# A change to a kernel

A Trainium2 kernel in Tile. Each change is traced through the code before it is run; then its result is given, and at the end why.

## The inputs

From the reference program:

~~~python
kernel_name = 'mk_conv_seq_d2_conv_nhwc256_26ab40'
~~~

The reference program's inputs, by name, type and shape:

~~~text
x: float32 [4, 64, 64, 256]
L0_conv_wq: float32 [256, 32]
L0_conv_bq: float32 [32]
L0_conv_wk: float32 [256, 32]
L0_conv_bk: float32 [32]
L0_conv_wv: float32 [256, 256]
L0_conv_bv: float32 [256]
L0_conv_gamma: float32 []
L1_conv_ln1_g: float32 [256]
L1_conv_ln1_b: float32 [256]
L1_conv_dw_w: float32 [3, 3, 1, 256]
L1_conv_dw_b: float32 [256]
L1_conv_dwln_g: float32 [256]
L1_conv_dwln_b: float32 [256]
L1_conv_off_w: float32 [256, 288]
L1_conv_off_b: float32 [288]
L1_conv_mask_w: float32 [256, 144]
L1_conv_mask_b: float32 [144]
L1_conv_inproj_w: float32 [256, 256]
L1_conv_inproj_b: float32 [256]
L1_conv_outproj_w: float32 [256, 256]
L1_conv_outproj_b: float32 [256]
L1_conv_ln2_g: float32 [256]
L1_conv_ln2_b: float32 [256]
L1_conv_fc1_w: float32 [256, 1024]
L1_conv_fc1_b: float32 [1024]
L1_conv_fc2_w: float32 [1024, 256]
L1_conv_fc2_b: float32 [256]
~~~

## The kernel

This version passes the check below. Parts that the changes do not touch are left out, as marked.

~~~python
from contextlib import ExitStack
import concourse.bass as bass
import concourse.tile as tile
from concourse import mybir
from concourse.masks import make_identity
from concourse._compat import with_exitstack
F32 = mybir.dt.float32
I32 = mybir.dt.int32
AF = mybir.ActivationFunctionType
ALU = mybir.AluOpType
AX = mybir.AxisListType
@with_exitstack
def tile_attention_dcnv3_block(
    ctx: ExitStack,
# ... lines 15 to 20 left out
):
    nc = tc.nc
    B, H, W, C = x.shape
    N = H * W
    P = 128
    NT = N // P
    NU = N // 256
    CQ = wq.shape[1]
    G, KP = 16, 9
    GC = C // G
    S = G * KP
    NOM = 3 * S
    HID = fc1_w.shape[1]
    NH = HID // P
    WP = W + 4
    WIN = 5
# ... lines 37 to 39 left out
    const = ctx.enter_context(tc.tile_pool(name="const", bufs=1))
    dram = ctx.enter_context(tc.tile_pool(name="dram", bufs=1, space=bass.MemoryType.DRAM))
    p2 = ctx.enter_context(tc.tile_pool(name="p2", bufs=2))
    p3 = ctx.enter_context(tc.tile_pool(name="p3", bufs=3))
    sm = ctx.enter_context(tc.tile_pool(name="sm", bufs=4))
    gp = ctx.enter_context(tc.tile_pool(name="gp", bufs=1))
    ps = ctx.enter_context(tc.tile_pool(name="ps", bufs=2, space=bass.MemoryType.PSUM))
    p1 = ctx.enter_context(tc.tile_pool(name="p1", bufs=1))
    main = ctx.enter_context(ExitStack())
    kv = main.enter_context(tc.tile_pool(name="kv", bufs=1))
    p8 = main.enter_context(tc.tile_pool(name="p8", bufs=8))
    win = main.enter_context(tc.tile_pool(name="win", bufs=6))
    ps_e = main.enter_context(tc.tile_pool(name="ps_e", bufs=1, space=bass.MemoryType.PSUM))
    ps_a = main.enter_context(tc.tile_pool(name="ps_a", bufs=1, space=bass.MemoryType.PSUM))
    ident = const.tile([P, P], F32, name="ident")
    make_identity(nc, ident)
    every = const.tile([P, P], F32, name="every")
    nc.vector.memset(every, 1.0)
    minus_half = const.tile([P, 2], F32, name="minus_half")
    nc.vector.memset(minus_half, -0.5)
    loads = []
    def loaded(t, src, now=False):
        if now:
            nc.scalar.dma_start(t, src)
        else:
            loads.append(lambda: nc.scalar.dma_start(t, src))
    def weight(src, name, now=False):
        t = const.tile([P, src.shape[0] // P, src.shape[1]], F32, name=name)
        loaded(t, src.rearrange("(k p) m -> p k m", p=P), now)
        return t
    def bcast(src, n, name, now=False):
        t = const.tile([P, n], F32, name=name)
        loaded(t, src.partition_broadcast(P), now)
        return t
    def per_channel(src, name, p=P):
# ... lines 75 to 81 stand in the diff
    for odd in range(2):
        t = const.tile([P, C // P, 4, CQ], F32, name=f"wkq{odd}")
        v = const.tile([P, 1], F32, name=f"bkq{odd}")
        for r in range(4):
            i = (r // 2 + odd) % 2
            nc.vector.tensor_copy(t[:, :, r, :], raw[:, :, i, :])
            nc.scalar.dma_start(v[r * CQ : (r + 1) * CQ, :], (bk, bq)[i].rearrange("(p o) -> p o", o=1))
        wkq.append(t.rearrange("p k r m -> p k (r m)"))
        bkq.append(v)
    wv_s = weight(wv, "wv_s", True)
    bv_s = bcast(bv, C, "bv_s", True)
    gamma_s = bcast(gamma, 1, "gamma_s")
    g1, b1 = per_channel(ln1_g, "g1"), per_channel(ln1_b, "b1")
    inw = weight(inproj_w, "inw")
    inb = bcast(inproj_b, C, "inb")
    dw = const.tile([P, C // P, KP], F32, name="dw")
    for k in range(C // P):
        loaded(dw[:, k, :], dw_w[:, :, 0, k * P : (k + 1) * P].rearrange("i j p -> p (i j)"))
# ... lines 100 to 107 left out
    om_w = const.tile([P, C // P, NOM], F32, name="om_w")
    om_b = const.tile([P, NOM], F32, name="om_b")
    def ordered(dst, offs, masks):
        nc.vector.tensor_copy(
            dst[:, : 2 * S].rearrange("p (t k g) -> p t k g", t=2, k=KP),
            offs.rearrange("p (g k t) -> p t k g", g=G, k=KP),
        )
        nc.vector.tensor_copy(
            dst[:, 2 * S :].rearrange("p (k g) -> p k g", k=KP),
            masks.rearrange("p (g k) -> p k g", g=G),
        )
    for k in range(C // P):
        raw = p1.tile([P, 2, NOM], F32, tag="om", name=f"raw_{k}")[:, 0, :]
        nc.sync.dma_start(raw[:, : 2 * S], off_w[k * P : (k + 1) * P, :])
        nc.sync.dma_start(raw[:, 2 * S :], mask_w[k * P : (k + 1) * P, :])
        ordered(om_w[:, k, :], raw[:, : 2 * S], raw[:, 2 * S :])
    raw = p1.tile([P, 2, NOM], F32, tag="om", name="raw_b")[:, 0, :]
    nc.sync.dma_start(raw[:, : 2 * S], off_b.partition_broadcast(P))
    nc.sync.dma_start(raw[:, 2 * S :], mask_b.partition_broadcast(P))
    ordered(om_b, raw[:, : 2 * S], raw[:, 2 * S :])
    zeros = p1.tile([P, WIN * C], F32, tag="acc", name="zeros")
    nc.vector.memset(zeros, 0.0)
    xp = dram.tile([B, H + 4, WP, C], F32, name="xp")
    himg = []
    for b in range(B):
        for y in (0, H + 2):
            nc.gpsimd.dma_start(
                xp[b, y : y + 2].rearrange("y w c -> (y w c)").rearrange("(p f) -> p f", p=P),
                zeros[:, : 2 * WP * C // P],
            )
        for w in (0, W + 2):
            nc.gpsimd.dma_start(
                xp[b, 2 : 2 + H, w : w + 2, :].rearrange("y w c -> y (w c)"), zeros[:H, : 2 * C]
            )
        h = dram.tile([P, C // P, H + 2, W], F32, tag=f"himg{b}", name=f"himg{b}")
        for y in (0, H + 1):
            nc.gpsimd.dma_start(h[:, :, y, :], zeros[:, : 2 * W].rearrange("p (k w) -> p k w", k=2))
        himg.append(h)
    hs = gp.tile([P, C // P, 6, WP], F32, name="hs")
    nc.vector.memset(hs, 0.0)
# ... lines 148 to 156 stand in the diff
    V = [kv.tile([P, 2, C + 1], F32, name=f"V{u}") for u in range(NU)]
    for v in V:
        nc.vector.memset(v[:, :, C : C + 1], 1.0)
    qd = dram.tile([B * NU, CQ, 256], F32, name="qd")
    vd = dram.tile([NU, P, 2, C], F32, name="vd")
    rall = gp.tile([P, B * NU, 2], F32, name="rall")
    least = gp.tile([P, 2, G], F32, name="least")
    nc.vector.memset(least, 1.0)
    most_ = gp.tile([P, 2, G], F32, name="most_")
    nc.vector.memset(most_, 1.0)
    def statistics(st, srcs, name):
        n = len(srcs)
        st["mv"] = mv = sm.tile([P, 2, 2], F32, tag="mv", name=f"mv_{name}")
        raw = sm.tile([P, 2, nc.vector.BN_STATS_DIM], F32, tag="st", name=f"st_{name}")
        for i, s in enumerate(srcs):
            nc.vector.bn_stats(raw[:, i, :], s)
        for i in range(n):
            nc.vector.bn_aggr(mv[:, i, :], raw[:, i, :])
        st["r"] = r = sm.tile([P, 2], F32, tag="rstd", name=f"rstd_{name}")
        nc.gpsimd.tensor_scalar(r[:, :n], mv[:, :n, 1], EPS, None, ALU.add)
        nc.gpsimd.tensor_tensor(r[:, :n], r[:, :n], minus_half[:, :n], ALU.pow)
    def shift(st, name, n=2):
        st["nm"] = sm.tile([P, 2], F32, tag="nm", name=f"nm_{name}")
        nc.vector.scalar_tensor_tensor(
            st["nm"][:, :n], st["mv"][:, :n, 0], -1.0, st["r"][:, :n], ALU.mult, ALU.mult
        )
    def normalised(st, srcs, name):
        nm = st["nm"]
        st["xn"] = xn = p1.tile([P, 2, C], F32, tag="xn", name=f"xn_{name}")
        for i, s in enumerate(srcs):
# ... lines 187 to 189 left out
    def scaled(pt, g, b, name, m=256):
        hT = p3.tile([P, C // P, 256], F32, tag="cT", name=f"hT_{name}")
        for k in range(C // P):
            nc.scalar.activation(
                hT[:, k, :m], pt[:, k, :m], AF.Identity, bias=b[:, k : k + 1], scale=g[:, k : k + 1]
            )
        return hT
    idle = const.tile([P, 1], F32, name="idle")
# ... lines 198 to 200 left out
    def rows4(r):
        return slice(r * CQ, (r + 1) * CQ)
    def transposed(src, name, n=2, pool=None, tag="m"):
        pt = (pool or ps).tile([P, C // P, 256], F32, tag=tag, name=f"pt_{name}")
        for k in range(C // P):
            for i in range(n):
                nc.tensor.transpose(
                    pt[:, k, i * P : (i + 1) * P], src[:, i, k * P : (k + 1) * P], ident
                )
        return pt
    T = 60.0
    WHEN = {
        "first": {
            "load": -30.0, "turn": 0.0, "copy": 0.6, "keys": 4.3, "key_bias": 5.4, "values": 5.5,
            "value_bias": 7.4,
        },
        "project": {
            "load": -8.0, "turn": 14.59, "copy": 19.06, "keys": 20.23, "key_bias": 21.3, "values": 24.48,
            "value_bias": 27.18,
        },
        "attention": {
            "load": -20.0, "e0": -5.48, "x0": -3.77, "e1": 1.23, "w0": 3.99, "w1": 6.55, "w2": 8.71,
            "w3": 18.86, "x1": 20.1, "e2": 24.15, "x2": 24.96, "w5": 27.12, "e3": 30.32, "w11": 32.05,
# ... lines 224 to 232 left out
        "front": {
            "inverse": 0.67, "residual": 1.94, "stats": 3.81, "shift": 4.26, "norm": 6.3, "turn": 8.65,
            "scale": 10.32, "project_in": 20.46, "store": 24.02, "keep": 37.44,
        },
        "plan": {
            "load": -32.0, "tap0": -4.53, "tap1": -4.08, "tap2": -1.32, "tap3": -0.19, "tap4": 7.76,
            "row": 12.0, "tap5": 16.0, "tap6": 25.94, "tap7": 25.95, "tap8": 25.98, "turn": 28.86,
# ... lines 240 to 264 left out
    def project(b, u):
        n = f"{b}_{u}"
        first = b == 0
        odd = u % 2
        st = {}
        def load():
            if first:
                xs = p8.tile([P, 2, C], F32, tag="ex", name=f"xs_{n}")
# ... lines 273 to 288 left out
        def key_bias():
            pkq = st["pkq"]
            for i in range(2):
                rows = rows4(2 * odd + i)
# ... lines 293 to 296 left out
            rows = rows4(2 - 2 * odd)
# ... lines 298 to 300 left out
        def values():
            st["pv"] = pv = ps.tile([P, 2, C], F32, tag="m", name=f"pv_{n}")
            for i in range(2):
                for k in range(C // P):
                    nc.tensor.matmul(
                        pv[:, i, :], lhsT=st["xT"][:, k, i * P : (i + 1) * P], rhs=wv_s[:, k, :],
                        start=(k == 0), stop=(k == 1),
                    )
# ... lines 309 to 322 left out
    class Attention:
# ... lines 324 to 331 left out
            self.x = p2.tile([P, 2, C], F32, tag="x1", name=f"x1_{self.n}")
# ... lines 333 to 371 left out
        def exponentials(self, g):
            for r in range(4):
                ex = p8.tile([P, 2, 256], F32, tag="ex", name=f"ex_{self.n}_{g}_{r}")
                nc.scalar.activation(ex, self.es[r], AF.Exp)
                self.ex[g, r] = ex
        def weighted(self, g, r):
# ... lines 378 to 381 left out
            ex = self.ex.pop((g, r))
# ... lines 383 to 398 left out
    def front(att):
        b, u, n = att.b, att.u, att.n
        st = {}
# ... lines 402 to 407 left out
        def residual():
            for i in range(2):
                nc.vector.scalar_tensor_tensor(
                    att.x[:, i, :], att.acc[i][:, :C], st["rg"][:, i : i + 1], att.x[:, i, :],
                    ALU.mult, ALU.add,
# ... lines 413 to 417 left out
        def turn():
            st["pt"] = transposed(st["xn"], f"f_{n}")
        def scale():
            st["hT"] = scaled(st["pt"], g1, b1, f"f{n}")
            for k in range(C // P):
                nc.sync.dma_start(
                    himg[b][:, k, 1 + 4 * u : 5 + 4 * u, :],
                    st["hT"][:, k, :].rearrange("p (r w) -> p r w", w=W),
                )
        def keep():
            nc.vector.tensor_add(att.x, att.x, ob.unsqueeze(1).to_broadcast([P, 2, C]))
            nc.sync.dma_start(x1d_[b * NU + u], att.x)
        def project_in():
            st["pp"] = ps.tile([P, 2, C], F32, tag="m", name=f"pp_{n}")
# ... lines 432 to 437 left out
        def store():
            xq = p1.tile([P, 2, C], F32, tag="xq", name=f"xq_{n}")
            nc.vector.tensor_add(xq, st["pp"], inb.unsqueeze(1).to_broadcast([P, 2, C]))
            for r in range(2):
                nc.sync.dma_start(
                    xp[b, 2 + 4 * u : 6 + 4 * u, 2 : 2 + W, :].rearrange("(q r) w c -> r w q c", r=2)[r],
                    xq[r * W : (r + 1) * W, :, :],
                )
        return {
            "inverse": inverse, "residual": residual, "stats": stats,
            "shift": lambda: shift(st, f"f{n}"), "norm": norm, "turn": turn, "scale": scale,
            "project_in": project_in, "store": store, "keep": keep,
        }
    def plan(b, u, wns, general):
        n = f"{b}_{u}"
        st = {}
        def load(r0, r1):
            for k in range(C // P):
                nc.sync.dma_start(
                    hs[:, k, r0:r1, 2 : 2 + W], himg[b][:, k, 4 * u + r0 : 4 * u + r1, :]
                )
        def tap(j, k):
            if (j, k) == (0, 0):
                st["cv"] = p1.tile([P, C // P, 256], F32, tag="cv", name=f"cv_{n}")
            acc = st["cv"][:, k, :].rearrange("p (r w) -> p r w", w=W)
            src = hs[:, k, j // 3 : j // 3 + 4, 1 + j % 3 : 1 + j % 3 + W]
            if j == 0:
                nc.scalar.activation(
                    acc, src, AF.Identity, bias=dwb[:, k : k + 1], scale=dw[:, k, 0:1]
                )
            else:
                nc.vector.scalar_tensor_tensor(acc, src, dw[:, k, j : j + 1], acc, ALU.mult, ALU.add)
# ... lines 470 to 472 left out
        def turn():
            st["pc"] = ps.tile([P, 2, C], F32, tag="m", name=f"pc_{n}")
            for i in range(2):
                for k in range(C // P):
                    nc.tensor.transpose(
                        st["pc"][:, i, k * P : (k + 1) * P], st["cv"][:, k, i * P : (i + 1) * P], ident
# ... lines 479 to 483 left out
        def turn2():
            st["pt"] = transposed(st["xn"], f"p_{n}")
        def gelu():
            pt = st["pt"]
            st["ge"] = p3.tile([P, C // P, 256], F32, tag="cT", name=f"ge_{n}")
            for k in range(C // P):
                nc.scalar.activation(
                    st["ge"][:, k, :], pt[:, k, :], AF.Gelu, bias=bd[:, k : k + 1], scale=gd[:, k : k + 1]
                )
        def heads(i):
            st["po", i] = ps.tile([P, NOM], F32, tag="m", name=f"po_{n}_{i}")
# ... lines 495 to 499 left out
        def biased(i):
            if i == 0:
                st["om"] = p1.tile([P, 2, NOM], F32, tag="om", name=f"om_{n}")
                st["ml"] = st["om"][:, :, 2 * S :].rearrange("p i (k g) -> p i k g", g=G)
            nc.vector.tensor_add(st["om"][:, i, :], st["po", i], om_b)
        def mask_exp():
            om = st["om"]
            if general:
                mm = sm.tile([P, 2, G], F32, tag="mm", name=f"mm_{n}")
                for i in range(2):
                    ml = st["ml"][:, i]
                    nc.vector.tensor_reduce(mm[:, i, :], ml.rearrange("p k g -> p g k"), AX.X, ALU.max)
                    nc.vector.tensor_sub(ml, ml, mm[:, i].unsqueeze(1).to_broadcast([P, KP, G]))
            nc.scalar.activation(om[:, :, 2 * S :], om[:, :, 2 * S :], AF.Exp)
        def outer_hat(i):
            if i == 0:
                st["hat"] = p1.tile([P, 3, 2, 2, S], F32, tag="hat", name=f"hat_{n}")
            hat = st["hat"]
            xy = st["om"][:, :, : 2 * S].rearrange("p i (t s) -> p i t s", t=2)
            nc.scalar.activation(hat[:, 2 * i], xy, AF.Relu, scale=(-1.0, 1.0)[i])
        def inner_hat():
            hat = st["hat"]
            nc.vector.scalar_tensor_tensor(
                hat[:, 1], hat[:, 0], 1.0, hat[:, 2], ALU.subtract, ALU.subtract, reverse0=True
            )
        def nearer():
            st["am"] = am = p1.tile([P, 2, S], F32, tag="am", name=f"am_{n}")
# ... lines 527 to 532 stand in the diff
                nc.vector.tensor_reduce(
                    ms[:, i, :], st["ml"][:, i].rearrange("p k g -> p g k"), AX.X, ALU.add
                )
        def count():
            far = p1.tile([P, 2, C], F32, tag="cv", name=f"far_{n}")[:, :, :S]
            nc.scalar.activation(far, st["am"], AF.Sign, bias=minus_half[:, 0:1], scale=-float(2**25))
            nc.scalar.activation(
                far, far, AF.Relu, accum_out=cnt[:, b * NU + u : b * NU + u + 1]
            )
        def invert():
            st["mr"] = mr = sm.tile([P, 2, G], F32, tag="mr", name=f"mr_{n}")
            nc.vector.reciprocal(mr, st["ms"])
        def bounds():
            nc.vector.tensor_tensor(least, least, st["ms"], ALU.min)
            nc.vector.tensor_tensor(most_, most_, st["ms"], ALU.max)
        def weigh():
            nc.vector.tensor_mul(
                st["ml"], st["ml"], st["mr"].unsqueeze(2).to_broadcast([P, 2, KP, G])
            )
            nc.sync.dma_start(omd_[b * NU + u], st["om"].rearrange("p i m -> p (i m)"))
        def near():
            st["mk"] = mk = p1.tile([P, 2, S], F32, tag="mk", name=f"mk_{n}")
            nc.vector.scalar_tensor_tensor(
                mk, st["am"], 0.0, st["om"][:, :, 2 * S :], ALU.is_ge, ALU.mult
            )
        def mask(i):
            hy = st["hat"][:, :, i, 1, :]
            nc.vector.tensor_mul(hy, hy, st["mk"][:, i].unsqueeze(1).to_broadcast([P, 3, S]))
        def product(i):
            if i == 0:
                st["us"] = p1.tile([P, 2, 3, 3, WIN, G], F32, tag="us", name=f"us_{n}")
            hat = st["hat"]
            st["pr"] = pr = p1.tile([P, 3, 3, 3, 3, G], F32, tag="pr", name=f"pr_{n}_{i}")
            nc.vector.tensor_mul(
                pr.rearrange("p a b c d g -> p a b (c d g)"),
                hat[:, :, i, 1, :].unsqueeze(1).to_broadcast([P, 3, 3, S]),
                hat[:, :, i, 0, :].unsqueeze(2).to_broadcast([P, 3, 3, S]),
            )
        def over_y(i, copies=False):
            pr, ut = st["pr"], st["us"][:, i]
            def at(jy, ky):
                return pr[:, :, jy, :, ky, :]
            if copies:
                nc.scalar.copy(ut[:, :, :, 0, :], at(0, 0))
                nc.scalar.copy(ut[:, :, :, 4, :], at(2, 2))
                return
            nc.vector.tensor_add(ut[:, :, :, 1, :], at(0, 1), at(1, 0))
            nc.vector.tensor_add(ut[:, :, :, 2, :], at(0, 2), at(1, 1))
            nc.vector.tensor_add(ut[:, :, :, 3, :], at(1, 2), at(2, 1))
            nc.vector.tensor_add(ut[:, :, :, 2, :], ut[:, :, :, 2, :], at(2, 0))
        def over_x(copies=False):
            us = st["us"]
            if copies:
                wns[b, u] = p1.tile([P, 2, WIN, WIN, G], F32, tag="wn", name=f"wn_{n}")
            wn = wns[b, u]
            def col(jx, kx):
                return us[:, :, jx, kx, :, :]
            if copies:
                nc.scalar.copy(wn[:, :, :, 0, :], col(0, 0))
                nc.scalar.copy(wn[:, :, :, 4, :], col(2, 2))
                return
            nc.vector.tensor_add(wn[:, :, :, 1, :], col(0, 1), col(1, 0))
            nc.vector.tensor_add(wn[:, :, :, 2, :], col(0, 2), col(1, 1))
            nc.vector.tensor_add(wn[:, :, :, 3, :], col(1, 2), col(2, 1))
            nc.vector.tensor_add(wn[:, :, :, 2, :], wn[:, :, :, 2, :], col(2, 0))
# ... lines 598 to 600 left out
        d["row"] = lambda: load(5, 6)
        for j in range(6, 9):
            d[f"tap{j}"] = lambda j=j: taps(j)
        d |= {
# ... lines 605 to 609 left out
            "weigh": weigh, "near": near, "mask0": lambda: mask(0), "mask1": lambda: mask(1),
# ... lines 611 to 619 left out
    def rows_at(b, y):
        if (b, y) not in shifted:
            t = win.tile([P, WIN, C], F32, tag="win", name=f"win_{b}_{y + 2}")
            for r in range(2):
                row0 = xp[b, y + 2 + r, 0:1, :]
                nc.sync.dma_start(
                    t[r * W : (r + 1) * W, :, :].rearrange("p d c -> p (d c)"),
                    bass.AP(xp.tensor, row0.offset, [[C, W], [1, WIN * C]]),
# ... lines 628 to 630 left out
    def sample(b, u, wns, sps):
        n = f"{b}_{u}"
        st = {}
        def rows(i, r):
            st["src", i, r] = rows_at(b, 4 * u + 2 * i + r - 2)
        def times(i, r):
            if i == 0 and r == 0:
                sps[b, u] = p1.tile([P, 2, C], F32, tag="sp", name=f"sp_{n}")
            src = st["src", i, r]
            st[r] = (p2 if r else p1).tile([P, WIN, C], F32, tag="add" if r else "acc", name=f"pw_{n}_{i}_{r}")
            nc.vector.tensor_mul(
                st[r].rearrange("p d (g c) -> p (d g) c", c=GC),
                src.rearrange("p d (g c) -> p (d g) c", c=GC),
                wns[b, u][:, i, r]
                .rearrange("p d g -> p (d g)").unsqueeze(2).to_broadcast([P, WIN * G, GC]),
# ... lines 646 to 648 left out
        def across(i, j):
            acc = st[0]
# ... lines 651 to 668 left out
    def finish(x1, sp, name, n=2, after=None):
        m = n * P
        st = {}
        def parts():
            return [st["x1"][:, i, :] for i in range(n)]
        def turn():
            st["x1"] = x1() if callable(x1) else x1
            st["pt"] = transposed(sp() if callable(sp) else sp, f"s_{name}", n)
        def copy():
            pt = st["pt"]
            st["sT"] = p3.tile([P, C // P, 256], F32, tag="cT", name=f"sT_{name}")
            nc.scalar.copy(st["sT"][:, :, :m], pt[:, :, :m])
        def project_out():
            st["po"] = po = ps.tile([P, 2, C], F32, tag="m", name=f"pout_{name}")
# ... lines 683 to 688 left out
        def added():
            nc.vector.tensor_add(st["x1"][:, :n, :], st["x1"][:, :n, :], st["po"][:, :n, :])
        def norm():
            normalised(st, parts(), f"b{name}")
        def raised():
            x1n = st["x1"][:, :n, :]
            nc.vector.tensor_add(x1n, x1n, f2b.unsqueeze(1).to_broadcast([P, n, C]))
        def turn2():
            st["pt"] = transposed(st["xn"], f"b_{name}", n)
        def scale():
            st["hT"] = scaled(st["pt"], g2, b2, f"b{name}", m)
        def hidden(c):
            st["ph", c] = ph = ps.tile([P, 256], F32, tag="m", name=f"ph_{name}_{c}")
# ... lines 702 to 706 left out
        def gelu(c):
            if c == 0:
                st["gT"] = gp.tile([P, NH, 256], F32, tag="gT", name=f"gT_{name}")
# ... lines 710 to 712 left out
        def narrowed(i):
            if i == 0:
                st["pm"] = ps.tile([P, 2, C], F32, tag="m", name=f"pmlp_{name}")
# ... lines 716 to 721 left out
        def end():
            nc.vector.tensor_add(st["x1"][:, :n, :], st["x1"][:, :n, :], st["pm"][:, :n, :])
            if after:
                after(st["x1"])
# ... lines 726 to 738 left out
    def back(b, u, sps):
        st = {}
        def load():
            st["x1"] = p2.tile([P, 2, C], F32, tag="x1b", name=f"x1b_{b}_{u}")
            nc.sync.dma_start(st["x1"], x1d_[b * NU + u])
        steps = finish(
            lambda: st["x1"], lambda: sps[b, u], f"{b}_{u}",
            after=lambda x1: nc.sync.dma_start(out_[b, u], x1),
        )
        return {"load": load} | steps
    def whole(general):
        shifted.clear()
        wns, sps = {}, {}
        steps = []
        def put(slot, stage, some, later=0.0):
            for name, fn in some.items():
                steps.append((slot * T + WHEN[stage][name] + later, len(steps), fn))
        for b in range(B):
            for u in range(NU):
                s = b * NU + u
                if b == 0:
                    put(-1, "first", project(b, u), 3.6 * u - 1.8 + WHEN["attention"]["e0"])
                else:
                    put(s - NU, "project", project(b, u))
                    i = u // 4 * 4 + u % 2 * 2
                    t = max(WHEN["attention"][f"w{j}"] for j in (i, i + 1))
                    steps.append(((NU * b - 1) * T + t + 0.5, len(steps), lambda u=u: value_load(u)))
                att = Attention(b, u, general)
                some = att.steps()
                if general and u == 0:
                    put(s, "general", {"e0": some.pop("e0"), "x0": some.pop("x0")})
                put(s, "attention", some)
                put(s, "tables", {k: lambda f=f: ready(f) for k, f in TABLES.items()})
                put(s + 1, "front", front(att))
                put(s + 2, "plan", plan(b, u, wns, general))
                put(s + 3, "sample", sample(b, u, wns, sps))
                put(s + 3, "back", back(b, u, sps))
        if not general:
            steps += [(3.5 * i - 55.0, len(steps) + i, fn) for i, fn in enumerate(loads)]
        steps.sort(key=lambda x: x[:2])
        with tc.manual_schedule(engines={nc.tensor.engine, nc.vector.engine, nc.scalar.engine, nc.gpsimd.engine}):
# ... lines 780 to 785 stand in the diff
    safe = p1.tile([P, B * NU * 2], F32, tag="am", name="safe")
    flat = rall.rearrange("p u i -> p (u i)")
    nc.vector.tensor_scalar(safe, flat, 1e9, None, ALU.is_le)
    nc.vector.scalar_tensor_tensor(safe, flat, 1e-15, safe, ALU.is_ge, ALU.mult)
# ... lines 790 to 966 stand in the diff
    "inproj_w", "inproj_b", "outproj_w", "outproj_b", "ln2_g", "ln2_b", "fc1_w", "fc1_b", "fc2_w", "fc2_b",
]
_INS = ["x"] + [f"L0_conv_{n}" for n in _L0] + [f"L1_conv_{n}" for n in _L1]
def kernel(**inputs):
    import numpy as _np
    import concourse.bacc as _bacc
    import concourse.tile as _tile
    from concourse import mybir as _mybir
    from concourse.bass_utils import run_bass_kernel_spmd as _run
    nc = _bacc.Bacc("TRN2", target_bir_lowering=False, num_devices=1)
    arrays, args = {}, []
    for name in _INS:
        a = _np.ascontiguousarray(inputs[name])
        if a.ndim == 0:
            a = a.reshape(1)
        arrays[f"in_{name}_dram"] = a
        args.append(nc.dram_tensor(f"in_{name}_dram", a.shape, _mybir.dt.from_np(a.dtype), kind="ExternalInput").ap())
    shape = tuple(arrays["in_x_dram"].shape)
    o = nc.dram_tensor("out_0_dram", shape, _mybir.dt.float32, kind="ExternalOutput").ap()
# ... lines 986 to 989 left out
~~~

## The check

Each version is built for the chip and then run in the instruction-level simulator with its race detector on. The run must end, and the outputs must be finite and agree with the reference within bounds. A version can fail by a data race, a semaphore race, a deadlock, NaN or inf, wrong values, a read of memory that it has not written, or a refusal by the build. The simulator fills memory that was never written with NaN and refuses most reads of bytes that still belong to an earlier tile. Tile gives a tile its slot at its first write; tiles of one tag take their slots in the order in which the code first writes them, while other ready work may be reordered; a deadlock over slots is found when the kernel is built.

## Change 1, to the kernel above

~~~diff
--- before.py
+++ after.py
@@ -75,7 +75,7 @@
         t = const.tile([p, src.shape[0] // p], F32, name=name)
         loaded(t, src.rearrange("(k p) -> p k", p=p))
         return t
-    raw = const.tile([P, C // P, 2, CQ], F32, name="raw_qk")
+    raw = p1.tile([P, C // P, 2, CQ], F32, tag="cv", name="raw_qk")
     for i, w in enumerate((wk, wq)):
         nc.sync.dma_start(raw[:, :, i, :], w.rearrange("(k p) m -> p k m", p=P))
     wkq, bkq = [], []
@@ -148,9 +148,44 @@
     x1d = dram.tile([B * N, C], F32, name="x1d")
     spd = dram.tile([B * N, C], F32, name="spd")
     omd = dram.tile([B * NU * P, 2 * NOM], F32, name="omd")
+    amd = dram.tile([B * NU * P, 2 * S], F32, name="amd")
     x1d_ = x1d.rearrange("(u q p) c -> u p q c", q=2, p=P)
     spd_ = spd.rearrange("(u q p) c -> u p q c", q=2, p=P)
     omd_ = omd.rearrange("(u p) m -> u p m", p=P)
+    amd_ = amd.rearrange("(u p) m -> u p m", p=P)
+    UN = B * NU
+    tab_s = dram.tile([2 * S, 4], F32, name="tab_s")
+    tab_u = dram.tile([UN, 2], F32, name="tab_u")
+    tab_n = dram.tile([2 * S], F32, name="tab_n")
+    def numbers(t, pattern, base, cm=0):
+        ti = p1.tile([P, 2 * S], I32, tag="am", name="numbers")[: t.shape[0], : t.shape[1]]
+        nc.gpsimd.iota(ti, pattern=pattern, base=base, channel_multiplier=cm)
+        nc.vector.tensor_copy(t, ti)
+    tab = p1.tile([P, WIN * C], F32, tag="acc", name="tab")
+    byp = tab[0:1, : 8 * S].rearrange("p (s f) -> p s f", f=4)
+    numbers(byp[:, :, 0], [[0, 2 * KP], [1, G]], 0)
+    numbers(byp[:, :, 1], [[0, 2], [1, 3], [0, 3 * G]], -1)
+    numbers(byp[:, :, 2], [[0, 6], [1, 3], [0, G]], -1)
+    numbers(byp[:, :, 3], [[1, 2], [0, S]], 0)
+    nc.vector.scalar_tensor_tensor(byp[:, :, 2], byp[:, :, 3], 2.0, byp[:, :, 2], ALU.mult, ALU.add)
+    nc.gpsimd.dma_start(tab_s.rearrange("(o s) f -> o (s f)", o=1), tab[0:1, : 8 * S])
+    tab = p1.tile([P, 2 * S], F32, tag="mk", name="tab_b")
+    byu = tab[0:1, : 2 * UN].rearrange("p (s f) -> p s f", f=2)
+    numbers(byu[:, :, 0], [[H + 4, B], [0, NU]], 0)
+    numbers(byu[:, :, 1], [[0, B], [4, NU]], 0)
+    nc.gpsimd.dma_start(tab_u.rearrange("(o s) f -> o (s f)", o=1), tab[0:1, : 2 * UN])
+    tab = p1.tile([P, 2 * S], F32, tag="mk", name="tab_c")
+    numbers(tab[0:1, :], [[1, 2 * S]], 1)
+    nc.gpsimd.dma_start(tab_n.rearrange("(o s) -> o s", o=1), tab[0:1, :])
+    where = gp.tile([P, 3], F32, name="where")
+    numbers(where[:, 0:1], [[0, 1]], 0, 1)
+    for r in range(2):
+        numbers(where[r * W : (r + 1) * W, 1:2], [[0, 1]], 0, 1)
+        nc.vector.memset(where[r * W : (r + 1) * W, 2:3], float(r))
+    rev = gp.tile([P, UN], F32, name="rev")
+    numbers(rev, [[-1, UN]], UN)
+    g16 = gp.tile([P, G], F32, name="g16")
+    numbers(g16, [[1, G]], 0)
     cnt = gp.tile([P, B * NU], F32, name="cnt")
     nc.vector.memset(cnt, 0.0)
     kTs = [[kv.tile([P, P], F32, name=f"kT{i}_{j}") for j in range(NT // 4)] for i in range(2)]
@@ -527,6 +562,7 @@
             nc.vector.tensor_tensor(
                 am, st["hat"][:, 1, :, 0, :], st["hat"][:, 1, :, 1, :], ALU.min
             )
+            nc.sync.dma_start(amd_[b * NU + u], am.rearrange("p i s -> p (i s)"))
         def sums():
             st["ms"] = ms = sm.tile([P, 2, G], F32, tag="ms", name=f"ms_{n}")
             for i in range(2):
@@ -780,6 +816,126 @@
             for _, _, fn in steps:
                 fn()
     whole(False)
+    FAR = float(4 * max(H, W))
+    BIG = 4096.0
+    ptr = gp.tile([P, 1], F32, name="ptr")
+    nc.vector.memset(ptr, BIG)
+    tot = gp.tile([P, 2], F32, name="tot")
+    scal = gp.tile([P, 40], F32, name="scal")
+    ints = gp.tile([P, 11], I32, name="ints")
+    nears = gp.tile([P, 4, GC], F32, name="nears")
+    chosen = gp.tile([P, UN], F32, name="chosen")
+    def gather(dst, src, idx):
+        nc.gpsimd.indirect_dma_start(
+            out=dst, out_offset=None, in_=src, in_offset=bass.IndirectOffsetOnAxis(ap=idx, axis=0)
+        )
+    def scatter(dst, idx, src):
+        nc.gpsimd.indirect_dma_start(
+            out=dst, out_offset=bass.IndirectOffsetOnAxis(ap=idx, axis=0), in_=src, in_offset=None
+        )
+    def wide(n, name):
+        return p8.tile([P, 2, 256], F32, tag="ex", name=name).rearrange("p i f -> p (i f)")[:, :n]
+    def far_round(units):
+        names = {}
+        def col(name, n=1):
+            if name not in names:
+                names[name] = sum(w for _, w in names.values()), n
+            o, n = names[name]
+            return scal[:, o : o + n]
+        def integer(k, src):
+            nc.vector.tensor_copy(ints[:, k : k + 1], src)
+            return ints[:, k : k + 1]
+        V_, st = nc.vector, {}
+        def unit():
+            t = wide(units, "f_u")
+            V_.scalar_tensor_tensor(t, cnt[:, :units], 0.0, rev[:, :units], ALU.is_gt, ALU.mult)
+            V_.tensor_reduce(col("u1"), t, AX.X, ALU.max)
+            V_.tensor_scalar(chosen[:, :units], rev[:, :units], col("u1"), None, ALU.is_equal)
+            V_.tensor_scalar(col("uu"), col("u1"), -1.0, float(UN), ALU.mult, ALU.add)
+            V_.scalar_tensor_tensor(col("uu"), col("u1"), 0.0, col("uu"), ALU.is_gt, ALU.mult)
+            V_.scalar_tensor_tensor(col("row"), col("uu"), float(P), where[:, 0:1], ALU.mult, ALU.add)
+            st["am"] = wide(2 * S, "f_am")
+            gather(st["am"], amd, integer(0, col("row")))
+            gather(col("by_u", 2), tab_u, integer(1, col("uu")))
+            st["sid"] = wide(2 * S, "f_sid")
+            nc.sync.dma_start(st["sid"], tab_n.partition_broadcast(P))
+        def point():
+            am, sid = st["am"], st["sid"]
+            V_.scalar_tensor_tensor(am, am, 0.0, sid, ALU.is_lt, ALU.mult)
+            V_.scalar_tensor_tensor(am, am, ptr, am, ALU.is_lt, ALU.mult)
+            V_.tensor_reduce(col("s1"), am, AX.X, ALU.max)
+            V_.tensor_scalar(col("s0"), col("s1"), 1.0, 0.0, ALU.subtract, ALU.max)
+            V_.tensor_scalar(col("i"), col("s0"), float(S), None, ALU.is_ge)
+            V_.scalar_tensor_tensor(col("at"), col("i"), float(2 * S), col("s0"), ALU.mult, ALU.add)
+            V_.scalar_tensor_tensor(col("at"), col("row"), float(2 * NOM), col("at"), ALU.mult, ALU.add)
+            gather(col("by_s", 4), tab_s, integer(2, col("s0")))
+            for k, name in enumerate(("x", "y", "m")):
+                if k:
+                    V_.tensor_scalar(col("at"), col("at"), float(S), None, ALU.add)
+                gather(col(name), omd.rearrange("r (m o) -> (r m) o", o=1), integer(8 + k, col("at")))
+            V_.scalar_tensor_tensor(col("tok"), col("uu"), 2.0, col("i"), ALU.mult, ALU.add)
+            V_.scalar_tensor_tensor(col("tok"), col("tok"), float(P), where[:, 0:1], ALU.mult, ALU.add)
+            st["tok"] = integer(4, col("tok"))
+        def left():
+            V_.tensor_sub(cnt[:, :units], cnt[:, :units], chosen[:, :units])
+            t = wide(units, "f_l")
+            V_.tensor_mul(t, cnt[:, :units], chosen[:, :units])
+            V_.tensor_reduce(col("left"), t, AX.X, ALU.add)
+            V_.tensor_scalar(col("left"), col("left"), 0.0, BIG, ALU.is_le, ALU.mult)
+            V_.tensor_add(ptr, col("s1"), col("left"))
+        def pixels():
+            by_s, by_u = col("by_s", 4), col("by_u", 2)
+            xy = col("xy", 2)
+            V_.scalar_tensor_tensor(xy[:, 0:1], by_s[:, 1:2], where[:, 1:2], col("x"), ALU.add, ALU.add)
+            V_.scalar_tensor_tensor(xy[:, 1:2], by_s[:, 2:3], where[:, 2:3], col("y"), ALU.add, ALU.add)
+            V_.tensor_add(xy[:, 1:2], xy[:, 1:2], by_u[:, 1:2])
+            V_.scalar_tensor_tensor(col("m"), col("u1"), 0.0, col("m"), ALU.is_gt, ALU.mult)
+            V_.tensor_scalar(xy, xy, -FAR, FAR, ALU.max, ALU.min)
+            fl, up, lo, hi, f1 = (col(k, 2) for k in ("fl", "up", "lo", "hi", "f1"))
+            V_.tensor_copy(ints[:, 5:7], xy)
+            V_.tensor_copy(fl, ints[:, 5:7])
+            V_.tensor_tensor(up, fl, xy, ALU.is_gt)
+            V_.tensor_sub(fl, fl, up)
+            V_.tensor_sub(lo, xy, fl)
+            V_.tensor_scalar(hi, lo, -1.0, 1.0, ALU.mult, ALU.add)
+            V_.tensor_scalar(f1, fl, 1.0, None, ALU.add)
+            V_.tensor_scalar(fl, fl, -1.0, float(W), ALU.max, ALU.min)
+            V_.tensor_scalar(f1, f1, -1.0, float(W), ALU.max, ALU.min)
+            V_.tensor_scalar(col("g0"), by_s[:, 0:1], float((2 * WP + 2) * G), None, ALU.add)
+            src = xp.rearrange("b y w (g c) -> (b y w g) c", c=GC)
+            for q, (cy, wy, cx, wx) in enumerate(
+                (cy, wy, cx, wx) for cy, wy in ((fl, hi), (f1, lo)) for cx, wx in ((fl, hi), (f1, lo))
+            ):
+                V_.tensor_add(col("ay"), cy[:, 1:2], by_u[:, 0:1])
+                V_.scalar_tensor_tensor(col("ay"), col("ay"), float(WP * G), col("g0"), ALU.mult, ALU.add)
+                V_.scalar_tensor_tensor(col("ax"), cx[:, 0:1], float(G), col("ay"), ALU.mult, ALU.add)
+                V_.scalar_tensor_tensor(
+                    col(f"w{q}"), wy[:, 1:2], col("m"), wx[:, 0:1], ALU.mult, ALU.mult
+                )
+                gather(nears[:, q, :], src, integer(q, col("ax")))
+        def rows():
+            st["sp"] = wide(C, "f_sp").rearrange("p (i c) -> p i c", i=1)
+            st["x1"] = wide(C, "f_x1").rearrange("p (i c) -> p i c", i=1)
+            gather(st["sp"][:, 0, :], spd, st["tok"])
+            gather(st["x1"][:, 0, :], x1d, st["tok"])
+        def summed():
+            v = nears[:, 0, :]
+            V_.tensor_scalar(v, v, col("w0"), None, ALU.mult)
+            for q in range(1, 4):
+                V_.scalar_tensor_tensor(v, nears[:, q, :], col(f"w{q}"), v, ALU.mult, ALU.add)
+            og = wide(G, "f_og")
+            V_.tensor_scalar(og, g16, col("by_s", 4)[:, 0:1], None, ALU.is_equal)
+            add = wide(C, "f_add").rearrange("p (g c) -> p g c", c=GC)
+            V_.tensor_mul(
+                add, og.unsqueeze(2).to_broadcast([P, G, GC]), v.unsqueeze(1).to_broadcast([P, G, GC])
+            )
+            sp = st["sp"][:, 0, :]
+            V_.tensor_add(sp, sp, add.rearrange("p g c -> p (g c)"))
+            scatter(spd, st["tok"], sp)
+        def store(x1):
+            scatter(out.rearrange("b h w c -> (b h w) c"), st["tok"], x1[:, 0, :])
+        d = {"unit": unit, "point": point, "left": left, "rows": rows, "pixels": pixels, "summed": summed}
+        return d | finish(lambda: st["x1"], lambda: st["sp"], "fx", 1, after=store)
     gx = main.enter_context(tc.tile_pool(name="gx", bufs=1))
     spread = gx.tile([P, P], F32, name="spread")
     nc.vector.memset(spread, 0.0)
@@ -790,177 +946,29 @@
     for t, op, bound in ((least, ALU.is_ge, 1e-15), (most_, ALU.is_le, 1e15)):
         t = t.rearrange("p i g -> p (i g)")
         nc.vector.scalar_tensor_tensor(safe[:, : 2 * G], t, bound, safe[:, : 2 * G], op, ALU.mult)
-    low = gx.tile([P, 1], F32, name="low")
-    nc.vector.tensor_reduce(low, safe, AX.X, ALU.min)
-    plow = ps.tile([1, P], F32, tag="m", name="plow")
-    nc.tensor.matmul(plow, lhsT=low, rhs=ident, start=True, stop=True)
-    again = gx.tile([1, 1], F32, name="again")
-    nc.vector.tensor_reduce(again, plow, AX.X, ALU.min)
-    nc.vector.tensor_scalar(again, again, -1.0, 1.0, ALU.mult, ALU.add)
-    again_i = gx.tile([1, 1], I32, name="again_i")
-    nc.vector.tensor_copy(again_i, again)
-    with tc.For_i(0, nc.values_load(again_i[0:1, 0:1], min_val=0, max_val=1), 1):
-        whole(True)
+    nc.vector.tensor_reduce(tot[:, 0:1], safe, AX.X, ALU.min)
+    def largest_of(n, name):
+        res = gp.tile([1, 2], I32, name=f"res_{name}")
+        for k in range(n):
+            pt = ps.tile([1, P], F32, tag="m", name=f"pt_{name}_{k}")
+            nc.tensor.matmul(pt, lhsT=tot[:, k : k + 1], rhs=ident, start=True, stop=True)
+            big = gp.tile([1, 1], F32, name=f"big_{name}_{k}")
+            nc.vector.tensor_reduce(big, pt, AX.X, ALU.max)
+            nc.vector.tensor_copy(res[:, k : k + 1], big)
+        return res
+    nc.vector.tensor_scalar(tot[:, 0:1], tot[:, 0:1], -1.0, 1.0, ALU.mult, ALU.add)
+    nc.vector.tensor_reduce(tot[:, 1:2], cnt, AX.X, ALU.add)
+    nc.vector.scalar_tensor_tensor(tot[:, 1:2], tot[:, 1:2], 0.0, tot[:, 0:1], ALU.is_gt, ALU.max)
+    res = largest_of(2, "any")
+    with tc.For_i(0, nc.values_load(res[0:1, 1:2], min_val=0, max_val=1), 1):
+        with tc.For_i(0, nc.values_load(res[0:1, 0:1], min_val=0, max_val=1), 1):
+            whole(True)
+        nc.vector.tensor_reduce(tot[:, 0:1], cnt, AX.X, ALU.add)
+        res = largest_of(1, "rounds")
+        with tc.For_i(0, nc.values_load(res[0:1, 0:1], min_val=0, max_val=UN * 2 * S), 1):
+            for step in far_round(UN).values():
+                step()
     main.close()
-    fx = ctx.enter_context(tc.tile_pool(name="fx", bufs=1))
-    UN = B * NU
-    FAR = float(4 * max(H, W))
-    BIG = 4096.0
-    def table(shape, pattern, base, name, halves=False, step=0, cm=0):
-        size = 1
-        for d in shape:
-            size *= d
-        ti = fx.tile([P, size], I32, tag="ti", name=f"{name}_i")
-        for r in range(2 if halves else 1):
-            rows = slice(r * W, (r + 1) * W) if halves else slice(0, P)
-            nc.gpsimd.iota(ti[rows], pattern=pattern, base=base + r * step, channel_multiplier=cm)
-        tf = fx.tile([P, size], F32, name=name)
-        nc.vector.tensor_copy(tf, ti)
-        return tf
-    part = table([1], [[0, 1]], 0, "part", cm=1)
-    uid1 = table([UN], [[1, UN]], 1, "uid1")
-    h0 = table([UN], [[0, B], [4, NU]], 0, "h0")
-    rb = table([UN], [[H + 4, B], [0, NU]], 0, "rb")
-    sid1 = table([2 * S], [[1, 2 * S]], 1, "sid1")
-    gid = table([2 * S], [[0, 2 * KP], [1, G]], 0, "gid")
-    iid = table([2 * S], [[1, 2], [0, S]], 0, "iid")
-    g16 = table([G], [[1, G]], 0, "g16")
-    bx = table([2, 3, 3 * G], [[0, 2], [1, 3], [0, 3 * G]], -1, "bx", halves=True, cm=1)
-    by = table([6, 3, G], [[0, 6], [1, 3], [0, G]], -1, "by", halves=True, step=1)
-    nc.vector.tensor_scalar(by[:, S:], by[:, S:], 2.0, None, ALU.add)
-    ptr = fx.tile([P, 1], F32, name="ptr")
-    nc.vector.memset(ptr, BIG)
-    tot = fx.tile([P, 1], F32, name="tot")
-    nc.vector.tensor_reduce(tot, cnt, AX.X, ALU.add)
-    ptot = ps.tile([1, P], F32, tag="m", name="ptot")
-    nc.tensor.matmul(ptot, lhsT=tot, rhs=ident, start=True, stop=True)
-    most = fx.tile([1, 1], F32, name="most")
-    nc.vector.tensor_reduce(most, ptot, AX.X, ALU.max)
-    most_i = fx.tile([1, 1], I32, name="most_i")
-    nc.vector.tensor_copy(most_i, most)
-    rounds = nc.values_load(most_i[0:1, 0:1], min_val=0, max_val=UN * 2 * S)
-    def gather(dst, src, idx):
-        nc.gpsimd.indirect_dma_start(
-            out=dst, out_offset=None, in_=src, in_offset=bass.IndirectOffsetOnAxis(ap=idx, axis=0)
-        )
-    def scatter(dst, idx, src):
-        nc.gpsimd.indirect_dma_start(
-            out=dst, out_offset=bass.IndirectOffsetOnAxis(ap=idx, axis=0), in_=src, in_offset=None
-        )
-    def integer(src, name, n=1):
-        t = fx.tile([P, n], I32, tag=f"int_{name}", name=f"int_{name}")
-        nc.vector.tensor_copy(t, src)
-        return t
-    def small(name, n=1):
-        return fx.tile([P, n], F32, tag=f"s_{name}", name=f"s_{name}")
-    with tc.For_i(0, rounds, 1):
-        cu = small("cu", UN)
-        nc.vector.scalar_tensor_tensor(cu, cnt, 0.0, uid1, ALU.is_gt, ALU.mult)
-        u1 = small("u1")
-        nc.vector.tensor_reduce(u1, cu, AX.X, ALU.max)
-        sel = small("sel", UN)
-        nc.vector.tensor_scalar(sel, uid1, u1, None, ALU.is_equal)
-        uu = small("uu")
-        nc.vector.tensor_scalar(uu, u1, 1.0, 0.0, ALU.subtract, ALU.max)
-        at_om = small("at_om")
-        nc.vector.scalar_tensor_tensor(at_om, uu, float(P), part, ALU.mult, ALU.add)
-        om = fx.tile([P, 2 * NOM], F32, tag="f_om", name="f_om")
-        gather(om, omd, integer(at_om, "om"))
-        om = om.rearrange("p (i m) -> p i m", i=2)
-        av = fx.tile([P, 2, 2 * S], F32, tag="f_av", name="f_av")
-        ab = fx.tile([P, 2, 2 * S], F32, tag="f_ab", name="f_ab")
-        nc.vector.tensor_scalar(av, om[:, :, : 2 * S], -1.0, 0.0, ALU.mult, ALU.max)
-        nc.vector.tensor_scalar(ab, om[:, :, : 2 * S], 0.0, None, ALU.max)
-        nc.vector.scalar_tensor_tensor(
-            av, av, 1.0, ab, ALU.subtract, ALU.subtract, reverse0=True
-        )
-        am = fx.tile([P, 2, S], F32, tag="f_am", name="f_am")
-        nc.vector.tensor_tensor(am, av[:, :, :S], av[:, :, S:], ALU.min)
-        am = am.rearrange("p i s -> p (i s)")
-        nc.vector.scalar_tensor_tensor(am, am, 0.0, sid1, ALU.is_lt, ALU.mult)
-        nc.vector.scalar_tensor_tensor(am, am, ptr, am, ALU.is_lt, ALU.mult)
-        s1 = small("s1")
-        nc.vector.tensor_reduce(s1, am, AX.X, ALU.max)
-        oh = fx.tile([P, 2 * S], F32, tag="f_oh", name="f_oh")
-        nc.vector.tensor_scalar(oh, sid1, s1, None, ALU.is_equal)
-        def pick(src, mask, dst, three=None):
-            t = fx.tile([P, 2 * S], F32, tag="f_pick", name="f_pick")
-            n = mask.shape[1]
-            tv, mv = t[:, :n], mask
-            if three:
-                tv = tv.rearrange("p (i s) -> p i s", i=2)
-                mv = mask.rearrange("p (i s) -> p i s", i=2)
-            nc.vector.tensor_mul(tv, src, mv)
-            nc.vector.tensor_reduce(dst, t[:, :n], AX.X, ALU.add)
-        xy, m, g, ti, rbs, h0s = small("xy", 2), small("m"), small("g"), small("ti"), small("rbs"), small("h0s")
-        at = fx.tile([P, 2, S], F32, tag="f_at", name="f_at")
-        nc.vector.tensor_add(at, om[:, :, :S], bx.rearrange("p (i s) -> p i s", i=2))
-        pick(at, oh, xy[:, 0:1], True)
-        at = fx.tile([P, 2, S], F32, tag="f_at", name="f_at2")
-        nc.vector.tensor_add(at, om[:, :, S : 2 * S], by.rearrange("p (i s) -> p i s", i=2))
-        pick(at, oh, xy[:, 1:2], True)
-        pick(om[:, :, 2 * S :], oh, m, True)
-        nc.vector.scalar_tensor_tensor(m, u1, 0.0, m, ALU.is_gt, ALU.mult)
-        pick(gid, oh, g)
-        pick(iid, oh, ti)
-        pick(rb, sel, rbs)
-        pick(h0, sel, h0s)
-        nc.vector.tensor_add(xy[:, 1:2], xy[:, 1:2], h0s)
-        nc.vector.tensor_scalar(xy, xy, -FAR, FAR, ALU.max, ALU.min)
-        fl, up, lo, hi = small("fl", 2), small("up", 2), small("lo", 2), small("hi", 2)
-        nc.vector.tensor_copy(fl, integer(xy, "xy", 2))
-        nc.vector.tensor_tensor(up, fl, xy, ALU.is_gt)
-        nc.vector.tensor_sub(fl, fl, up)
-        nc.vector.tensor_sub(lo, xy, fl)
-        nc.vector.tensor_scalar(hi, lo, -1.0, 1.0, ALU.mult, ALU.add)
-        f1 = small("f1", 2)
-        nc.vector.tensor_scalar(f1, fl, 1.0, None, ALU.add)
-        nc.vector.tensor_scalar(fl, fl, -1.0, float(W), ALU.max, ALU.min)
-        nc.vector.tensor_scalar(f1, f1, -1.0, float(W), ALU.max, ALU.min)
-        nc.vector.tensor_scalar(g, g, float((2 * WP + 2) * G), None, ALU.add)
-        corners = []
-        for cy, wy in ((fl, hi), (f1, lo)):
-            at_y, wm = small("at_y"), small("wm")
-            nc.vector.tensor_add(at_y, cy[:, 1:2], rbs)
-            nc.vector.scalar_tensor_tensor(at_y, at_y, float(WP * G), g, ALU.mult, ALU.add)
-            nc.vector.tensor_mul(wm, wy[:, 1:2], m)
-            for cx, wx in ((fl, hi), (f1, lo)):
-                q = len(corners)
-                at_x, wc = small("at_x"), small(f"wc{q}")
-                nc.vector.scalar_tensor_tensor(at_x, cx[:, 0:1], float(G), at_y, ALU.mult, ALU.add)
-                nc.vector.tensor_mul(wc, wm, wx[:, 0:1])
-                px = small(f"px{q}", GC)
-                gather(px, xp.rearrange("b y w (g c) -> (b y w g) c", c=GC), integer(at_x, f"at{q}"))
-                corners.append((px, wc))
-        v = small("v", GC)
-        nc.vector.tensor_scalar(v, corners[0][0], corners[0][1], None, ALU.mult)
-        for px, wc in corners[1:]:
-            nc.vector.scalar_tensor_tensor(v, px, wc, v, ALU.mult, ALU.add)
-        nc.vector.tensor_scalar(g, g, float((2 * WP + 2) * G), None, ALU.subtract)
-        og = small("og", G)
-        nc.vector.tensor_scalar(og, g16, g, None, ALU.is_equal)
-        tok = small("tok")
-        nc.vector.scalar_tensor_tensor(tok, uu, 2.0, ti, ALU.mult, ALU.add)
-        nc.vector.scalar_tensor_tensor(tok, tok, float(P), part, ALU.mult, ALU.add)
-        tok_i = integer(tok, "tok")
-        sp = fx.tile([P, 1, C], F32, tag="f_sp", name="f_sp")
-        gather(sp[:, 0, :], spd, tok_i)
-        x1 = fx.tile([P, 1, C], F32, tag="f_x1", name="f_x1")
-        gather(x1[:, 0, :], x1d, tok_i)
-        add = fx.tile([P, G, GC], F32, tag="f_add", name="f_add")
-        nc.vector.tensor_mul(
-            add, og.unsqueeze(2).to_broadcast([P, G, GC]), v.unsqueeze(1).to_broadcast([P, G, GC])
-        )
-        nc.vector.tensor_add(sp[:, 0, :], sp[:, 0, :], add.rearrange("p g c -> p (g c)"))
-        scatter(spd, tok_i, sp[:, 0, :])
-        for step in finish(x1, sp, "fx", 1).values():
-            step()
-        scatter(out.rearrange("b h w c -> (b h w) c"), tok_i, x1[:, 0, :])
-        nc.vector.tensor_sub(cnt, cnt, sel)
-        left = small("left")
-        pick(cnt, sel, left)
-        nc.vector.tensor_scalar(left, left, 0.0, BIG, ALU.is_le, ALU.mult)
-        nc.vector.tensor_add(ptr, s1, left)
 _L0 = ["wq", "bq", "wk", "bk", "wv", "bv", "gamma"]
 _L1 = [
     "ln1_g", "ln1_b", "dw_w", "dw_b", "dwln_g", "dwln_b", "off_w", "off_b", "mask_w", "mask_b",
~~~

### Trace

1. Hunks in order.
- `raw_qk` moves from `const` to p1, tag "cv" (bufs=1).
- New DRAM tiles `amd`, `tab_s`, `tab_u`, `tab_n`. The helper `numbers` (GpSimd iota into tag "am", vector copy) fills `tab` (tags "acc", "mk"), `where`, `rev`, `g16`.
- `nearer` stores `am` to `amd_`.
- New gp tiles `ptr`, `tot`, `scal` [P,40], `ints` [P,11], `nears`, `chosen`; `far_round` uses p8 tag "ex" through `wide`.
- The tail becomes an outer `For_i` holding two inner `For_i`; `largest_of` uses ps tag "m"; pool `fx` and its loop go.

2. Sizes. C=256, G=16, GC=16, S=144, 2S=288, NOM=432. A unit is 256 tokens in 4 rows, so W=64, and H=64 is assumed from the shared clamp `float(W)`; then NU=16. CQ=32, since four blocks of CQ rows fill P.

3. `raw_qk` is 2·2·32 floats = 512 B, below the 2048 B of "cv". Its readers are the eight copies `t[:, :, r, :]`, all written before the first `cv_` tile. The slot is released long before `tap`, so no cycle forms.

4. Slots in `numbers`. Each call writes a new "am" tile and reads it once, so the single slot passes along. `tab` takes "acc" after `zeros`, whose readers are the GpSimd padding DMAs and wait on nothing later. Lines 187-189 and 198-200 are left out and a further use of `zeros` there is not shown. The iota and the copy cover the same slice `[: t.shape[0], : t.shape[1]]`, so no unwritten byte is read.

5. Pattern counts against t.shape[1]=288: 18·16=288; 2·3·48=288; 6·3·16=288; 2·144=288. `byu`: B·NU=UN. `tab[0:1, : 8*S]` is 1152 of 1280 floats, and all four columns are written before the DMA. The y table: `[[0,6],[1,3],[0,G]]` minus 1, plus 2·i, equals the old `by` with +2 on the second half; the old r step is now `where[:, 2]`.

6. Partition offset in `where`. For r=1, `t = where[64:128, 1:2]`, `ti` is partitions 0..63 with value = partition index 0..63. `tensor_copy(t, ti)` reads partitions 0-63 and writes 64-127. The Trainium skill, "VectorE: DVE Perf Modes", restricts start partitions only among SBUF inputs, and its held() model treats the output's start quadrant as separate from the input's. A 64-partition copy from quadrant 0 to quadrant 2 has one input, and the value is p mod 64, the column. This is read as legal.

7. `amd` write. `am` is [P,2,S], fully written by the `min` one line above; `amd_[s]` is [128, 288]. Every unit s=0..UN-1 writes its rows in `whole(False)`, so any gathered row uu·128+p is defined. Tile holds the "am" slot until the DMA has read it; `count` and `near` only read `am`.

8. `scal` columns, by first use. u1 0, uu 1, row 2, by_u 3-4, s1 5, s0 6, i 7, at 8, by_s 9-12, x 13, y 14, m 15, tok 16, left 17, xy 18-19, fl/up/lo/hi/f1 20-29, g0 30, ay 31, ax 32, w0..w3 33-36 (w0 follows ax). That is 37 ≤ 40. The offset `sum(w for _, w in names.values())` is evaluated before the insertion, which is right. Each column is written before it is read in a trip.

9. `ints` columns: 0 row, 1 uu, 2 s0, 8-10 at, 4 tok, 5-6 xy, 0-3 corners. Column 4 survives `pixels` (q ≤ 3), and `scatter(out…, st["tok"])` reads it last. Columns 0-2 are rewritten after gathers read them as offsets; the offset AP is an operand on a Tile tile, so the rewrite is a tracked write-after-read.

10. Unit choice. rev[j]=UN−j, u1 = max over units with cnt>0, uu = UN−u1. With u1=0, `chosen` is all zero (rev ≥ 1) and uu is masked to 0. Row 0·128+p is then valid, and `m` is zeroed by `u1 > 0`. With u1=0 and far points absent, s1=0 and s0=0.

11. Offset index. s0 = i·144+s. at = i·288 + s0 = i·432+s = i·NOM+s, plus row·864. x at +0, y at +144, mask at +288, matching `om` layout (t k g, then masks). Largest value UN·128·864 = 1.77M·B, under 2^24 for B ≤ 9. tok = (2uu+i)·128+p matches `x1d_` "(u q p)".

12. Idle partitions scatter. A finished partition has u1=0, uu=0, ptr: left=0 gives ptr=s1+BIG. It may find a far point in unit 0 again, but m=0 adds nothing, and it rewrites its own token from `spd` and `x1d`. Indices differ per partition, so they are unique. Moving `left` earlier is harmless: `ptr` was read in `point`.

13. Weights. w = wy·m·wx; `og` compares `g16` with `by_s[:,0]`, the plain group; g0 adds (2·WP+2)·G. Identical to the old arithmetic. Scalars: `by_s[:,1:2]` + pointer `where[:,1:2]` + x, all fp32 starting at partition 0.

14. "ex" slots per trip: f_u, f_am, f_sid, f_l, f_sp, f_x1, f_og, f_add: eight tiles on bufs=8, all written and read inside the loop body. `finish` uses ps, p3, p1, sm, gp tags, none held across the loop from outside. No slot wait closes on itself.

15. Space. The old loop ran after `main.close()`; now it borrows "ex" inside `main`. Added to gp: where, rev, g16, ptr, tot, scal 160 B, ints, nears 256 B, chosen, and the res/big tiles; with padding about 1-1.5 KiB. Freed: 512 B from const, and `low`, `again`, `again_i` from gx. "am" (1152 B) and "mk" (1152 B) keep their sizes. The total cannot be formed from the printed lines; the move of `raw_qk` suggests a thin margin.

16. Tail control. tot0 = 1 − min(safe), res0 = its max: redo flag. tot1 = max(sum cnt > 0, tot0), res1: outer trip count 0 or 1. Both `tot` columns are written before the matmuls. `res_any` and `res_rounds` have different names, hence different tags, and `res_rounds[0,0]` is the only element loaded and is written. `res_any` is read inside the outer loop and was written before it. Rounds are counted after `whole(True)`, as before. Nested dynamic loops use registers; the Trainium skill does not say how many are available, and two levels is shallow.

17. Weighing. Indices, tables, slots and first writes all close. Remaining risks, none shown by a printed line: an SBUF overrun from step 15, a builder check on the shifted copy, on the single-element gather from `omd`, or on the nested loops. The riskiest new access is the gather of `amd` by `row`, closed by `nc.sync.dma_start(amd_[b * NU + u], …)` in `nearer` for every unit. The forecast is a pass, with a build refusal as the likeliest alternative.

Verdict before the run: it passes the check (chance of passing: 62 in 100).

### Result

The version passed the check.

## Why change 1 passed

A near version deadlocked:

~~~text
DeadlockException: Deadlock detected!
Tile res_rounds_76042 (needed by I-76047, InstTensorCopy from kernel.py::957) is waiting for a slot of tag 'res' of pool 'gp' (bufs=1); all of that tag's slots are held by res_any_30355.
If the tiles on a line above must be live at the same time, raise bufs= for their tag or give some of them another tag.
  line 994, in kernel: with _tile.TileContext(nc) as tc:
~~~

From that version to this one:

~~~diff
--- before.py
+++ after.py
@@ -949,9 +949,9 @@
     nc.vector.tensor_reduce(tot[:, 0:1], safe, AX.X, ALU.min)
     def largest_of(n, name):
-        res = gp.tile([1, 2], I32, tag="res", name=f"res_{name}")
+        res = gp.tile([1, 2], I32, name=f"res_{name}")
         for k in range(n):
             pt = ps.tile([1, P], F32, tag="m", name=f"pt_{name}_{k}")
             nc.tensor.matmul(pt, lhsT=tot[:, k : k + 1], rhs=ident, start=True, stop=True)
-            big = gp.tile([1, 1], F32, tag="big", name=f"big_{name}_{k}")
+            big = gp.tile([1, 1], F32, name=f"big_{name}_{k}")
             nc.vector.tensor_reduce(big, pt, AX.X, ALU.max)
             nc.vector.tensor_copy(res[:, k : k + 1], big)
~~~

The easiest place to break was the tail, where `largest_of` runs once before the outer `tc.For_i` and once inside it. The first result is read inside that loop: `nc.values_load(res[0:1, 0:1], min_val=0, max_val=1)` is the trip count around `whole(True)`. The second result is first written later in the same body, by `nc.vector.tensor_copy(res[:, k : k + 1], big)`.

In the near version both tiles carried `tag="res"` in `gp`, which has `bufs=1`. The message names the pair: `res_rounds_76042` waits for the slot of tag 'res', and `res_any_30355` holds it. The likely reading is that a tile written outside a loop and read inside it keeps its slot until the loop ends, while the loop cannot end without the copy into `res_rounds`.

The rule comes from the message: tiles of one tag that are live together need more `bufs` or another tag. The line that keeps this version right is `res = gp.tile([1, 2], I32, name=f"res_{name}")`. Without the shared `tag`, `res_any` and `res_rounds` no longer compete, as the pass shows. The message does not blame `big`; keeping `tag="big"` alone is not run.

The pass also covers the gather of `amd`, whose rows `nearer` writes for every unit. It settles nothing about the chip for the partition-shifted copy into `where`.

The trace in hindsight. Step 16 decided it: `res_any` and `res_rounds` have separate tags, and `res_any` is read inside the outer loop. It stated both facts without following them to the deadlock; step 17 ranked the `amd` gather first instead.

Step 2 is right in "so W=64", since 256 tokens in 4 rows give 64; the recount holds, as do steps 5, 8, 11 and 14. 

Step 2 assumed H=64. Step 4 rested on left-out lines for `zeros`. Step 6 read the shifted copy as legal without a stated rule. Step 15 formed no total.

The result settles space, the nested loops, the shifted copy and the `omd` gather for the build, and for the simulator only on the trips that these inputs ran.

To carry over. When one helper allocates a tile both before a dynamic `For_i` and inside it, check whether the outer tile is still read in the loop body. If it is, the two tiles, in SBUF as here, must not share a tag with `bufs=1`.
